# Compressed interaction network with embedding gathers and a three-layer top MLP

A Trainium2 kernel in raw Bass, and a series of changes to it. Each change is traced through the code, then its result is given.

The kernel handles 1024 samples as 16 streams of 64, and `ORDER` interleaves the three interaction layers of neighbouring streams as phases. The pool gathers embeddings into `emb`, the sync engine stores them to `scratch` and loads them back as `base` and as sixteen `rolled` chunks. In each phase the vector engine multiplies chunks by `xk_ps` into the `zd` slots and, where the plan gives it any, the pool multiplies others by `xk_sb` into the `zg` slots, while the tensor engine contracts the products into `acc` in the order of `PLAN.merged`. The scalar engine's `evacuate` copies `acc` back to `xk_ps`, `xk_sb` and `relu_ab`, the vector engine reduces `relu_ab` into `zpart`, and the tensor and scalar engines run the top MLP per pair of streams, among the items of later phases or after the last one. Every order between engines comes from counting semaphores, and each engine follows its own program order.

## The inputs

The reference program's inputs, by name, type and shape:

~~~text
dense_ctx: float32 [1024, 16]
ids: int32 [1024, 32]
tbl_0: float32 [1250, 16]
tbl_1: float32 [1000, 16]
tbl_2: float32 [1000, 16]
tbl_3: float32 [1000, 16]
tbl_4: float32 [125000, 16]
tbl_5: float32 [1250, 16]
tbl_6: float32 [12500, 16]
tbl_7: float32 [1000, 16]
tbl_8: float32 [1000, 16]
tbl_9: float32 [12500, 16]
tbl_10: float32 [1000, 16]
tbl_11: float32 [12500, 16]
tbl_12: float32 [12500, 16]
tbl_13: float32 [12500, 16]
tbl_14: float32 [1000, 16]
tbl_15: float32 [1250, 16]
tbl_16: float32 [1000, 16]
tbl_17: float32 [125000, 16]
tbl_18: float32 [1250, 16]
tbl_19: float32 [1000, 16]
tbl_20: float32 [12500, 16]
tbl_21: float32 [12500, 16]
tbl_22: float32 [12500, 16]
tbl_23: float32 [1250, 16]
tbl_24: float32 [125000, 16]
tbl_25: float32 [1000, 16]
tbl_26: float32 [125000, 16]
tbl_27: float32 [1000, 16]
tbl_28: float32 [12500, 16]
tbl_29: float32 [125000, 16]
tbl_30: float32 [1250, 16]
tbl_31: float32 [1000, 16]
W_top1: float32 [208, 512]
b_top1: float32 [512]
W_top2: float32 [512, 256]
b_top2: float32 [256]
W_top3: float32 [256, 1]
L0_rec_W0: float32 [32, 32, 64]
L0_rec_W1: float32 [32, 64, 64]
L0_rec_W2: float32 [32, 64, 64]
~~~

## The kernel

This version passes the check below.

~~~python
from contextlib import ExitStack
import numpy as np
import concourse.bass as bass
from concourse import mybir
F32 = mybir.dt.float32
I32 = mybir.dt.int32
U32 = mybir.dt.uint32
ALU = mybir.AluOpType
ACT = mybir.ActivationFunctionType
AX_X = mybir.AxisListType.X
P = 128
FIELDS = 32
DIM = 16
BATCH = 1024
MAPS = 64
SAMPLES = 64
COLS = SAMPLES * DIM
HALF = 512
SH = SAMPLES // 2
STREAMS = BATCH // SAMPLES
TB = 2 * SAMPLES
TILES = BATCH // TB
GROUPS = P // FIELDS
GATHERS = SAMPLES // GROUPS
ROWS = 2 * FIELDS
NCH = FIELDS * MAPS // P
BASES = [1, 5, 9, 13, 0, 2, 3, 4, 6, 7, 8, 10, 11, 12, 14, 15]
L0CH = 4
H1, H2 = 512, 256
DENSE = 16
ZD_ROWS = MAPS + DENSE
Y_ROW = 96
ZD_BUFS = 3
ZG_BUFS = 4
DMA_RING = 8192
CHUNKS = {(0, 0): [(4, 0)], (0, 1): [(4, 0), (10, 2)], (0, 2): [(12, 4)],
          (1, 0): [(4, 0)], (1, 1): [(14, 2)], (1, 2): [(4, 1), (8, 3)]}
CHUNKS_AT = {(0, 1): [(14, 2)], (0, 2): [(6, 1), (8, 1)], (STREAMS - 1, 2): [(12, 4)]}
ORDER = [(0, 0, 0), (0, 1, 0), (1, 0, 0), (0, 2, 0), (1, 1, 0), (0, 2, 1)]
for _t in range(1, TILES):
    ORDER += [(2 * _t - 1, 2, 0), (2 * _t, 0, 0), (2 * _t - 1, 2, 1), (2 * _t, 1, 0), (2 * _t + 1, 0, 0),
              (2 * _t, 1, 1), (2 * _t + 1, 1, 0), (2 * _t, 2, 0)]
ORDER += [(STREAMS - 1, 2, 0)]
SUMS_AFTER = [5, 5, 4]
GATHERS_FIRST = 24
GATHERS_EARLY = 8
GATHERS_AFTER = {(0, 1, 1): [3, 3], (1, 1, 0): [3, 3], (0, 2, 0): [3, 3, 2, 2], (1, 2, 0): [3], (1, 2, 1): [2, 2, 3]}
GATHERS_AFTER_AT = {(0, 1, 0): [4, 6], (0, 2, 0): [3], (1, 1, 0): [3, 4], (0, 2, 1): [4],
                    (STREAMS - 1, 2, 0): [0, 0, 0, 0]}
GATHERS_MORE = {(2 * t, 1, 1): 3 for t in range(1, 6)}
def chunks(stream, layer):
    return CHUNKS_AT.get((stream, layer), CHUNKS[stream % 2, layer])
class Plan:
    def __init__(self):
        self.dve, self.pool, self.merged = [], [], []
        nd = ng = 0
        for stream, layer, part in ORDER:
            parts = chunks(stream, layer)
            first = sum(map(sum, parts[:part]))
            split = first + parts[part][0]
            n = split + parts[part][1]
            dve = [("dve", nd + i, j, min(2, split - j)) for i, j in enumerate(range(first, split, 2))]
            pool = [("pool", ng + i, j, 1) for i, j in enumerate(range(split, n))]
            merged, taken = [], 0
            for i, item in enumerate(dve):
                merged.append(item)
                while taken < len(pool) and (taken + 1) * len(dve) <= (i + 1) * (len(pool) + 1):
                    merged.append(pool[taken])
                    taken += 1
            self.dve.append(dve)
            self.pool.append(pool)
            self.merged.append(merged + pool[taken:])
            nd += len(dve)
            ng += len(pool)
PLAN = Plan()
def last_part(q):
    stream, layer, part = ORDER[q]
    return part == len(chunks(stream, layer)) - 1
def end_of(stream, layer):
    return ORDER.index((stream, layer, len(chunks(stream, layer)) - 1))
def phases_to(stream, layer):
    return sum(last_part(q) for q in range(end_of(stream, layer) + 1))
def phase_before(stream, layer):
    if layer > 0:
        return stream, layer - 1
    return (stream - 2, 2) if stream > 1 else None
def sums_at():
    items = [(q, x) for q in range(len(ORDER)) for x in range(len(PLAN.dve[q]))]
    at = {}
    for q, (_, layer, _) in enumerate(ORDER):
        if last_part(q):
            i = items.index((q, len(PLAN.dve[q]) - 1)) + SUMS_AFTER[layer]
            at[q] = items[i] if i < len(items) else None
    return at
def evacuations(stream, layer):
    return sum(last_part(q) and ORDER[q][1] < 2 for q in range(end_of(stream, layer) + 1))
def build_cin_tower(nc, ids, dense_t, tables, w0a, w0b, w12, wtop1, btop1, wtop2, btop2, wtop3, eye, out):
    with ExitStack() as ctx:
        def sb(name, shape, dt=F32):
            return ctx.enter_context(nc.sbuf_tensor(name, shape, dt))
        def psum(name, shape):
            return ctx.enter_context(nc.psum_tensor(name, shape, F32))
        def sem(name):
            return ctx.enter_context(nc.semaphore(name))
        rolled = sb("rolled", [P, 2, NCH, COLS])
        zd = sb("zd", [P, ZD_BUFS, 2, COLS])
        zg = sb("zg", [P, ZG_BUFS, COLS])
        xk_sb = sb("xk_sb", [P, 2, COLS])
        base = sb("base", [P, COLS])
        relu_ab = sb("relu_ab", [P, 2, HALF])
        emb = sb("emb", [P, 2, GATHERS * DIM])
        ids_sb = sb("ids_sb", [P, 1 + STREAMS * GATHERS], I32)
        index = sb("index", [P, STREAMS * GATHERS], I32)
        w0 = sb("w0", [P, L0CH + 1, MAPS])
        w12_sb = sb("w12_sb", [P, 2, NCH, MAPS])
        wt1a = sb("wt1a", [P, H1])
        wt1b = sb("wt1b", [ZD_ROWS, H1])
        wt2 = sb("wt2", [P, H1 // P, H2])
        wt3 = sb("wt3", [P, H2 // P])
        bt1 = sb("bt1", [P, H1 // P])
        bt2 = sb("bt2", [P, H2 // P])
        eye_sb = sb("eye_sb", [P, P])
        zpart = sb("zpart", [P, 2, 3, 2, SH])
        z01 = sb("z01", [P, TB])
        z2d_y = sb("z2d_y", [P, BATCH])
        h1 = sb("h1", [P, H1 // P, TB])
        h2 = sb("h2", [P, H2 // P, TB])
        z2d, y_sb = z2d_y[0:ZD_ROWS, :], z2d_y[Y_ROW:Y_ROW + 1, :]
        w0rev = zg[:, 0, 0:L0CH * MAPS].rearrange("p (j k) -> p j k", k=MAPS)
        acc = psum("acc", [P, 2, HALF])
        xk_ps = psum("xk_ps", [P, 2, COLS])
        stage = psum("stage", [P, HALF])
        mlp = psum("mlp", [P, HALF])
        scratch = nc.dram_tensor("x0_scratch", [STREAMS, ROWS, COLS], F32, kind="Internal").ap()
        first_ids_in = sem("first_ids_in")
        later_ids_in = sem("later_ids_in")
        first_index = sem("first_index")
        later_index = sem("later_index")
        w0_in = sem("w0_in")
        w0_ready = sem("w0_ready")
        const_in = sem("const_in")
        const_count = 16 * 10
        gathered = [sem("gathered_a"), sem("gathered_b")]
        scratch_in = [sem("scratch_a_in"), sem("scratch_b_in")]
        base_in = sem("base_in")
        rolled_in = [[sem(f"rolled_{'ab'[s]}{j}_in") for j in range(NCH)] for s in range(2)]
        base_ps = sem("base_ps")
        squares_ready = sem("squares_ready")
        zd_ready = sem("zd_ready")
        zd_used = sem("zd_used")
        zg_ready = sem("zg_ready")
        zg_used = sem("zg_used")
        xk_ps_ready = sem("xk_ps_ready")
        xk_sb_ready = sem("xk_sb_ready")
        relu_ready = sem("relu_ready")
        reduced = sem("reduced")
        zsum_done = sem("zsum_done")
        zsum_sb = sem("zsum_sb")
        h1_done = sem("h1_done")
        h1_sb = sem("h1_sb")
        h2_done = sem("h2_done")
        h2_sb = sem("h2_sb")
        y_done = sem("y_done")
        y_ready = sem("y_ready")
        last_z01_done = sem("last_z01_done")
        last_z01_sb = sem("last_z01_sb")
        last_z2_done = sem("last_z2_done")
        last_z2_sb = sem("last_z2_sb")
        last_h1_done = sem("last_h1_done")
        last_h1_sb = sem("last_h1_sb")
        last_h2_done = sem("last_h2_done")
        last_h2_sb = sem("last_h2_sb")
        out_done = sem("out_done")
        block = ctx.enter_context(nc.Block())
        def repeated(x, w):
            return bass.AP(x.tensor, x.offset, [x.ap[0], [0, w], x.ap[-1]])
        def by_half(x):
            return x.rearrange("p (s h b) -> p s h b", s=2, h=2)
        last_h1_bank = [xk_ps[:, 0, 0:TB], xk_ps[:, 0, HALF:HALF + TB], stage[:, 0:TB], acc[:, 0, 0:TB]]
        last_h2_bank = [mlp[:, 0:TB], acc[:, 1, 0:TB]]
        last_y_bank = xk_ps[0:1, 0, 0:TB]
        @block.sync
        def _(sp):
            def store_scratch(i):
                sp.wait_ge(gathered[i % 2], 16 * GATHERS * (i // 2 + 1))
                for copy in range(2):
                    sp.dma_start(scratch[i, copy * FIELDS:(copy + 1) * FIELDS, :].rearrange(
                        "f (g c) -> (f g) c", g=GROUPS), emb[:, i % 2, :]).then_inc(scratch_in[i % 2], 16)
            def rows_from(first, i, step):
                return bass.AP(scratch.tensor, scratch.offset + (i * ROWS + first) * COLS,
                               [[COLS, FIELDS], [step * COLS, GROUPS], [1, COLS]])
            def load_stream(i):
                s = i % 2
                sp.wait_ge(scratch_in[s], 32 * (i // 2 + 1))
                if i > 0:
                    sp.wait_ge(base_ps, 2 * i)
                    sp.wait_ge(squares_ready, i)
                sp.dma_start(base[:, :], rows_from(0, i, 0)).then_inc(base_in, 16)
                user = (i - 2, 2) if i > 1 else (i, 1)
                for who, n, first, w in [x for q in range(len(ORDER)) if ORDER[q][:2] == user
                                         for x in PLAN.merged[q]]:
                    if i > 1:
                        sp.wait_ge(zd_ready if who == "dve" else zg_ready, n + 1)
                    for j in range(first, first + w):
                        sp.dma_start(rolled[:, s, j, :], rows_from(BASES[j], i, 1)).then_inc(rolled_in[s][j], 16)
            sp.dma_start(ids_sb[:, 0:1 + GATHERS], ids[:, 0:1 + GATHERS]).then_inc(first_ids_in, 16)
            sp.dma_start(ids_sb[:, 1 + GATHERS:], ids[:, 1 + GATHERS:]).then_inc(later_ids_in, 16)
            sp.dma_start(w0[:, :, :], w0a).then_inc(w0_in, 16)
            sp.dma_start(w0rev, w0b).then_inc(w0_in, 16)
            sp.dma_start(w12_sb[:, 0, :, :], w12[0]).then_inc(const_in, 16)
            sp.dma_start(w12_sb[:, 1, :, :], w12[1]).then_inc(const_in, 16)
            sp.dma_start(eye_sb[:, :], eye).then_inc(const_in, 16)
            sp.dma_start(wt1a[:, :], wtop1[0:P, :]).then_inc(const_in, 16)
            sp.dma_start(wt1b[:, :], wtop1[P:P + ZD_ROWS, :]).then_inc(const_in, 16)
            sp.dma_start(wt2[:, :, :], wtop2.rearrange("(c p) n -> p c n", p=P)).then_inc(const_in, 16)
            sp.dma_start(wt3[:, :], wtop3).then_inc(const_in, 16)
            sp.dma_start(bt1[:, :], btop1).then_inc(const_in, 16)
            sp.dma_start(bt2[:, :], btop2).then_inc(const_in, 16)
            sp.dma_start(z2d[MAPS:ZD_ROWS, :], dense_t).then_inc(const_in, 16)
            for i in range(STREAMS):
                store_scratch(i)
                load_stream(i)
            sp.wait_ge(y_ready, TILES)
            sp.dma_start(out.rearrange("b o -> o b"), y_sb[:, :]).then_inc(out_done, 16)
            sp.wait_ge(out_done, 16)
        @block.gpsimd
        def _(pool):
            def gather(g):
                i, c = g // GATHERS, g % GATHERS
                if c == 0:
                    if i == 1:
                        pool.wait_ge(later_index, 1)
                    if i > 1:
                        pool.wait_ge(scratch_in[i % 2], 32 * (i // 2))
                pool.indirect_dma_start(emb[:, i % 2, c * DIM:(c + 1) * DIM], None, tables,
                                        bass.IndirectOffsetOnAxis(index[:, g:g + 1].bitcast(U32), 0)
                                        ).then_inc(gathered[i % 2], 16)
            def product(q, n, j):
                stream, layer, _ = ORDER[q]
                s = stream % 2
                if n >= ZG_BUFS:
                    pool.wait_ge(zg_used, n - ZG_BUFS + 1)
                if layer == 1:
                    pool.wait_ge(rolled_in[s][j], 16 * (stream // 2 + 1))
                nc.gpsimd.tensor_tensor(zg[:, n % ZG_BUFS, :], rolled[:, s, j, :], xk_sb[:, s, :],
                                        ALU.mult).then_inc(zg_ready, 1)
            total = STREAMS * GATHERS
            pool.wait_ge(first_index, 1)
            done = 0
            def gathers(n):
                nonlocal done
                for g in range(done, min(total, done + n)):
                    gather(g)
                    done = g + 1
            gathers(GATHERS_FIRST)
            pool.wait_ge(zd_ready, len(PLAN.dve[0]))
            gathers(GATHERS_EARLY)
            for q, (stream, layer, part) in enumerate(ORDER):
                if PLAN.pool[q]:
                    pool.wait_ge(xk_sb_ready, 4 * evacuations(*phase_before(stream, layer)))
                for x, (_, n, j, _) in enumerate(PLAN.pool[q]):
                    product(q, n, j)
                    gathers(GATHERS_AFTER_AT.get(ORDER[q], GATHERS_AFTER.get((stream % 2, layer, part)))[x])
                gathers(GATHERS_MORE.get(ORDER[q], 0))
        @block.vector
        def _(dve):
            dve.wait_ge(first_ids_in, 16)
            nc.vector.tensor_tensor(index[:, 0:GATHERS], ids_sb[:, 1:1 + GATHERS],
                                    ids_sb[:, 0:1].to_broadcast([P, GATHERS]), ALU.add).then_inc(first_index, 1)
            dve.wait_ge(later_ids_in, 16)
            nc.vector.tensor_tensor(index[:, GATHERS:], ids_sb[:, 1 + GATHERS:],
                                    ids_sb[:, 0:1].to_broadcast([P, (STREAMS - 1) * GATHERS]),
                                    ALU.add).then_inc(later_index, 1)
            dve.wait_ge(w0_in, 32)
            nc.vector.tensor_tensor(w0[:, 0:L0CH, :], w0[:, 0:L0CH, :], w0rev,
                                    ALU.add).then_inc(w0_ready, 1)
            def reduce_d(q):
                stream, layer, _ = ORDER[q]
                s, t = stream % 2, stream // 2
                if layer == 0 and s == 0 and t > 1:
                    dve.wait_ge(zsum_done, t - 1)
                dve.wait_ge(relu_ready, phases_to(stream, layer))
                nc.vector.tensor_reduce(zpart[:, t % 2, layer, s, :],
                                        relu_ab[:, s, :].rearrange("p (b d) -> p b d", d=DIM),
                                        AX_X, ALU.add).then_inc(reduced, 1)
            sums = sums_at()
            for q, (stream, layer, _) in enumerate(ORDER):
                s = stream % 2
                if layer == 0:
                    dve.wait_ge(base_ps, 2 * (stream + 1))
                else:
                    dve.wait_ge(xk_ps_ready, 4 * evacuations(*phase_before(stream, layer)))
                for x, (_, n, j, w) in enumerate(PLAN.dve[q]):
                    if n >= ZD_BUFS:
                        dve.wait_ge(zd_used, n - ZD_BUFS + 1)
                    for c in range(j, j + w):
                        if layer == 0 or (layer == 1 and c >= L0CH):
                            dve.wait_ge(rolled_in[s][c], 16 * (stream // 2 + 1))
                    nc.vector.tensor_tensor(zd[:, n % ZD_BUFS, 0:w, :], rolled[:, s, j:j + w, :],
                                            repeated(xk_ps[:, s, :], w), ALU.mult).then_inc(zd_ready, 1)
                    for r in sums:
                        if sums[r] == (q, x):
                            reduce_d(r)
            for r in sums:
                if sums[r] is None:
                    reduce_d(r)
        @block.scalar
        def _(act):
            def base_to_ps(i):
                s = i % 2
                if i > 1:
                    act.wait_ge(zd_ready, PLAN.dve[end_of(i - 2, 2)][-1][1] + 1)
                act.wait_ge(base_in, 16 * (i + 1))
                for h in range(2):
                    nc.scalar.copy(xk_ps[:, s, h * HALF:(h + 1) * HALF],
                                   base[:, h * HALF:(h + 1) * HALF]).then_inc(base_ps, 1)
            def squares(i):
                nc.scalar.activation(xk_sb[:, i % 2, :], base[:, :], ACT.Square).then_inc(squares_ready, 1)
            def evacuate(stream, layer):
                s = stream % 2
                who, n, _, _ = PLAN.merged[end_of(stream, layer)][-1]
                act.wait_ge(zd_used if who == "dve" else zg_used, n + 1)
                if layer < 2:
                    copies = [(xk_ps, xk_ps_ready), (xk_sb, xk_sb_ready)]
                    if (s, layer) != (0, 0):
                        copies.reverse()
                    for dst, ready in copies:
                        for h in range(2):
                            for copy in range(2):
                                nc.scalar.activation(
                                    dst[copy * MAPS:(copy + 1) * MAPS, s, h * HALF:(h + 1) * HALF],
                                    acc[h * MAPS:(h + 1) * MAPS, s, :], ACT.Relu).then_inc(ready, 1)
                before = phase_before(stream, layer)
                if before is not None:
                    act.wait_ge(reduced, phases_to(*before))
                nc.scalar.activation(relu_ab[:, s, :], acc[:, s, :], ACT.Relu).then_inc(relu_ready, 1)
            def zsum_to_sb(m):
                act.wait_ge(zsum_done, m + 1)
                nc.scalar.copy(z01[:, :], mlp[:, 0:TB]).then_inc(zsum_sb, 1)
                nc.scalar.copy(z2d[0:MAPS, m * TB:(m + 1) * TB], mlp[0:MAPS, TB:2 * TB]).then_inc(zsum_sb, 1)
            def h1_to_sb(m):
                act.wait_ge(h1_done, m + 1)
                for c in range(H1 // P):
                    nc.scalar.activation(h1[:, c, :], mlp[:, c * TB:(c + 1) * TB], ACT.Relu,
                                         bias=bt1[:, c:c + 1]).then_inc(h1_sb, 1)
            def h2_to_sb(m):
                act.wait_ge(h2_done, m + 1)
                for c in range(H2 // P):
                    nc.scalar.activation(h2[:, c, :], mlp[:, c * TB:(c + 1) * TB], ACT.Relu,
                                         bias=bt2[:, c:c + 1]).then_inc(h2_sb, 1)
            def y_to_sb(m):
                act.wait_ge(y_done, m + 1)
                nc.scalar.copy(y_sb[:, m * TB:(m + 1) * TB], mlp[0:1, 0:TB]).then_inc(y_ready, 1)
            base_to_ps(0)
            squares(0)
            evacuate(0, 0)
            base_to_ps(1)
            squares(1)
            evacuate(0, 1)
            evacuate(1, 0)
            evacuate(1, 1)
            act.wait_ge(const_in, const_count)
            for t in range(1, TILES):
                a, b, m = 2 * t, 2 * t + 1, t - 1
                base_to_ps(a)
                evacuate(a - 2, 2)
                squares(a)
                evacuate(a, 0)
                base_to_ps(b)
                evacuate(b - 2, 2)
                squares(b)
                evacuate(b, 0)
                zsum_to_sb(m)
                h1_to_sb(m)
                evacuate(a, 1)
                h2_to_sb(m)
                y_to_sb(m)
                evacuate(b, 1)
            evacuate(STREAMS - 2, 2)
            evacuate(STREAMS - 1, 2)
            act.wait_ge(last_z01_done, 1)
            nc.scalar.copy(z01[:, :], stage[:, 0:TB]).then_inc(last_z01_sb, 1)
            m = TILES - 1
            act.wait_ge(last_z2_done, 1)
            nc.scalar.copy(z2d[0:MAPS, m * TB:], mlp[0:MAPS, TB:2 * TB]).then_inc(last_z2_sb, 1)
            for c in range(H1 // P):
                act.wait_ge(last_h1_done, c + 1)
                nc.scalar.activation(h1[:, c, :], last_h1_bank[c], ACT.Relu, bias=bt1[:, c:c + 1]
                                     ).then_inc(last_h1_sb, 1)
            for c in range(H2 // P):
                act.wait_ge(last_h2_done, c + 1)
                nc.scalar.activation(h2[:, c, :], last_h2_bank[c], ACT.Relu, bias=bt2[:, c:c + 1]
                                     ).then_inc(last_h2_sb, 1)
            act.wait_ge(y_done, TILES)
            nc.scalar.copy(y_sb[:, m * TB:], last_y_bank).then_inc(y_ready, 1)
        @block.tensor
        def _(pe):
            def phase(q, between={}):
                stream, layer, part = ORDER[q]
                s = stream % 2
                merged = PLAN.merged[q]
                before = phase_before(stream, layer)
                if before is not None and part == 0:
                    pe.wait_ge(relu_ready, phases_to(*before))
                for i, (who, n, j, w) in enumerate(merged):
                    pe.wait_ge(zd_ready if who == "dve" else zg_ready, n + 1)
                    for c in range(w):
                        weights = w0[:, j + c, :] if layer == 0 else w12_sb[:, layer - 1, j + c, :]
                        z = zd[:, n % ZD_BUFS, c, :] if who == "dve" else zg[:, n % ZG_BUFS, :]
                        for h in range(2):
                            end = nc.tensor.matmul(acc[h * MAPS:(h + 1) * MAPS, s, :], weights,
                                                   z[:, h * HALF:(h + 1) * HALF],
                                                   start=(j + c == 0),
                                                   stop=(i == len(merged) - 1 and c == w - 1
                                                         and last_part(q)))
                    end.then_inc(zd_used if who == "dve" else zg_used, 1)
                    if layer == 0 and i == 0:
                        pe.wait_ge(squares_ready, stream + 1)
                        for h in range(2):
                            nc.tensor.matmul(acc[h * MAPS:(h + 1) * MAPS, s, :], w0[:, L0CH, :],
                                             xk_sb[:, s, h * HALF:(h + 1) * HALF], start=False, stop=False)
                    if i in between:
                        between[i]()
            def half_sums(m, dst, layer):
                for h in range(2):
                    end = nc.tensor.matmul(by_half(dst)[:, :, h, :], eye_sb[:, h * MAPS:(h + 1) * MAPS],
                                           zpart[:, m % 2, layer, :, :], start=True, stop=True)
                return end
            def zsum(m):
                pe.wait_ge(reduced, phases_to(2 * m + 1, 2))
                if m > 0:
                    pe.wait_ge(y_ready, m)
                half_sums(m, mlp[0:MAPS, 0:TB], 0)
                half_sums(m, mlp[MAPS:P, 0:TB], 1)
                half_sums(m, mlp[0:MAPS, TB:2 * TB], 2).then_inc(zsum_done, 1)
            def mlp1(m):
                pe.wait_ge(zsum_sb, 2 * (m + 1))
                for c in range(H1 // P):
                    dst = mlp[:, c * TB:(c + 1) * TB]
                    nc.tensor.matmul(dst, wt1a[:, c * P:(c + 1) * P], z01[:, :], start=True, stop=False)
                    end = nc.tensor.matmul(dst, wt1b[:, c * P:(c + 1) * P], z2d[:, m * TB:(m + 1) * TB],
                                           start=False, stop=True)
                end.then_inc(h1_done, 1)
            def mlp2(m):
                pe.wait_ge(h1_sb, 4 * (m + 1))
                for c in range(H2 // P):
                    for k in range(H1 // P):
                        end = nc.tensor.matmul(mlp[:, c * TB:(c + 1) * TB], wt2[:, k, c * P:(c + 1) * P],
                                               h1[:, k, :], start=(k == 0), stop=(k == H1 // P - 1))
                end.then_inc(h2_done, 1)
            def mlp3(m):
                pe.wait_ge(h2_sb, 2 * (m + 1))
                for k in range(H2 // P):
                    end = nc.tensor.matmul(mlp[0:1, 0:TB], wt3[:, k:k + 1], h2[:, k, :],
                                           start=(k == 0), stop=(k == H2 // P - 1))
                end.then_inc(y_done, 1)
            pe.wait_ge(w0_ready, 1)
            pe.wait_ge(const_in, const_count)
            def last_sums():
                pe.wait_ge(reduced, phases_to(STREAMS - 1, 1))
                half_sums(TILES - 1, stage[0:MAPS, 0:TB], 0)
                half_sums(TILES - 1, stage[MAPS:P, 0:TB], 1).then_inc(last_z01_done, 1)
            for q in range(6):
                phase(q)
            for m in range(TILES - 1):
                q = 6 + 8 * m
                for x in range(5):
                    phase(q + x)
                phase(q + 5, {0: lambda: zsum(m), 4: lambda: mlp1(m)})
                phase(q + 6, {2: lambda: mlp2(m), 6: lambda: mlp3(m)})
                phase(q + 7)
            phase(len(ORDER) - 1, {6: last_sums})
            m = TILES - 1
            pe.wait_ge(last_z01_sb, 1)
            pe.wait_ge(relu_ready, phases_to(STREAMS - 2, 2))
            for c in range(H1 // P):
                nc.tensor.matmul(last_h1_bank[c], wt1a[:, c * P:(c + 1) * P], z01[:, :], start=True, stop=False)
            pe.wait_ge(y_ready, m)
            pe.wait_ge(reduced, phases_to(STREAMS - 1, 2))
            half_sums(m, mlp[0:MAPS, TB:2 * TB], 2).then_inc(last_z2_done, 1)
            pe.wait_ge(last_z2_sb, 1)
            for c in range(H1 // P):
                nc.tensor.matmul(last_h1_bank[c], wt1b[:, c * P:(c + 1) * P], z2d[:, m * TB:],
                                 start=False, stop=True).then_inc(last_h1_done, 1)
            for k in range(H1 // P):
                pe.wait_ge(last_h1_sb, k + 1)
                for c in range(H2 // P):
                    end = nc.tensor.matmul(last_h2_bank[c], wt2[:, k, c * P:(c + 1) * P], h1[:, k, :],
                                           start=(k == 0), stop=(k == H1 // P - 1))
                    if k == H1 // P - 1:
                        end.then_inc(last_h2_done, 1)
            for k in range(H2 // P):
                pe.wait_ge(last_h2_sb, k + 1)
                end = nc.tensor.matmul(last_y_bank, wt3[:, k:k + 1], h2[:, k, :],
                                       start=(k == 0), stop=(k == H2 // P - 1))
            end.then_inc(y_done, 1)
def layout(inputs):
    p = np.arange(P)
    base = np.array(BASES)
    m = (base[:, None] + p[None, :] % 4 + p[None, :] // 4) % FIELDS
    h = np.broadcast_to(p % MAPS, m.shape)
    w12 = np.stack([np.asarray(inputs[f"L0_rec_W{n}"])[m, h].transpose(1, 0, 2) for n in (1, 2)])
    W0 = np.asarray(inputs["L0_rec_W0"])
    h0 = np.broadcast_to(p // 4, m.shape)
    w0a = np.zeros((P, L0CH + 1, MAPS), np.float32)
    w0a[:, 0:L0CH] = W0[m, h0].transpose(1, 0, 2)[:, 0:L0CH]
    w0a[0:P:4, L0CH] = W0[np.arange(FIELDS), np.arange(FIELDS)]
    w0b = np.array(W0[h0, m].transpose(1, 0, 2)[:, 0:L0CH])
    w0b[3:P:4, L0CH - 1] = 0.0
    tables = [np.asarray(inputs[f"tbl_{f}"]) for f in range(FIELDS)]
    first = np.concatenate([[0], np.cumsum([len(x) for x in tables])[:-1]]).astype(np.int32)
    ids = np.asarray(inputs["ids"]).reshape(STREAMS, GROUPS, GATHERS, FIELDS).transpose(3, 1, 0, 2)
    ids = np.concatenate([np.repeat(first, GROUPS)[:, None], ids.reshape(P, STREAMS * GATHERS)], axis=1)
    return {
        "ids": ids.astype(np.int32),
        "dense_t": np.asarray(inputs["dense_ctx"]).T,
        "tables": np.concatenate(tables),
        "w0a": w0a, "w0b": w0b, "w12": w12,
        "wtop1": np.asarray(inputs["W_top1"]), "btop1": np.asarray(inputs["b_top1"]).reshape(-1, P).T,
        "wtop2": np.asarray(inputs["W_top2"]), "btop2": np.asarray(inputs["b_top2"]).reshape(-1, P).T,
        "wtop3": np.asarray(inputs["W_top3"]).reshape(-1, P).T,
        "eye": np.eye(P, dtype=np.float32),
    }
def kernel(**inputs):
    from concourse import bacc
    from concourse.bass_utils import run_bass_kernel_spmd
    arrays = {f"{k}_in": np.ascontiguousarray(v) for k, v in layout(inputs).items()}
    nc = bacc.Bacc("TRN2", target_bir_lowering=False, num_devices=1,
                   dynamic_dma_scratch_size=DMA_RING)
    aps = {k[:-3]: nc.dram_tensor(k, v.shape, mybir.dt.from_np(v.dtype), kind="ExternalInput").ap()
           for k, v in arrays.items()}
    out = nc.dram_tensor("y_out", (BATCH, 1), F32, kind="ExternalOutput").ap()
    build_cin_tower(nc, out=out, **aps)
    r = run_bass_kernel_spmd(nc, [arrays], core_ids=[0])
    return r.results[0]["y_out"]
~~~

## The check

Each version is built for the chip and then run in the instruction-level simulator with its race detector on. The run must end, and the outputs must be finite and agree with the reference within bounds. A version can fail by a data race (a PSUM bank conflict among them), a semaphore race, a deadlock, NaN or inf, wrong values, a read of memory that it has not written, or a refusal by the build. The simulator fills memory that was never written with NaN and refuses most reads of bytes that still belong to an earlier tile.

## Change 1, to the kernel above

~~~diff
--- before.py
+++ after.py
@@ -321,10 +321,7 @@
                 who, n, _, _ = PLAN.merged[end_of(stream, layer)][-1]
                 act.wait_ge(zd_used if who == "dve" else zg_used, n + 1)
                 if layer < 2:
-                    copies = [(xk_ps, xk_ps_ready), (xk_sb, xk_sb_ready)]
-                    if (s, layer) != (0, 0):
-                        copies.reverse()
-                    for dst, ready in copies:
+                    for dst, ready in ((xk_ps, xk_ps_ready), (xk_sb, xk_sb_ready)):
                         for h in range(2):
                             for copy in range(2):
                                 nc.scalar.activation(
@@ -469,7 +466,7 @@
                 phase(q + 5, {0: lambda: zsum(m), 4: lambda: mlp1(m)})
                 phase(q + 6, {2: lambda: mlp2(m), 6: lambda: mlp3(m)})
                 phase(q + 7)
-            phase(len(ORDER) - 1, {6: last_sums})
+            phase(len(ORDER) - 1, {10: last_sums})
             m = TILES - 1
             pe.wait_ge(last_z01_sb, 1)
             pe.wait_ge(relu_ready, phases_to(STREAMS - 2, 2))
~~~

The change makes `evacuate` fill `xk_ps` before `xk_sb` in every phase below layer 2 and moves the `last_sums` hook of the final phase from index 6 to index 10. Two things are to be checked: whether each reader of `xk_ps` and `xk_sb` waits on that buffer's own semaphore, and whether the final phase's `merged` list reaches the index at which `last_sums` is called.

`evacuate` adds to `xk_ps_ready` only with a write to `xk_ps`, and to `xk_sb_ready` only with a write to `xk_sb`, four times each: two values of `h` by two of `copy`. In layers 1 and 2 the vector engine reads `xk_ps` behind `4 * evacuations(...)` of the first, and the pool reads `xk_sb` behind the same multiple of the second. Layer 0 uses `base_ps` and `squares_ready`. No wait stands between the eight copies, so their order is free.

The last entry of `ORDER` is (15, 2, 0), with chunks `(STREAMS - 1, 2): [(12, 4)]`. Twelve vector chunks in pairs give 6 items and the pool gives 4, so `merged` has 10 items and `i` runs from 0 to 9. `if i in between` never meets 10, and `last_sums` is never called.

Only `last_sums` adds to `last_z01_done`. The scalar engine stops at `act.wait_ge(last_z01_done, 1)`, before the copy that adds to `last_z01_sb`. The tensor engine stops at `pe.wait_ge(last_z01_sb, 1)`, so the last `y_done` and `y_ready` never come, and the sync engine never leaves `sp.wait_ge(y_ready, TILES)`.

Verdict: it deadlocks.

Result: the version deadlocked.

~~~text
DeadlockException: Deadlock detected!
simulate(): machine quiescent with 14 timeline(s) still parked — deadlock:
  Core 0: ACT is stuck at I-3064 (TensorCopy, kernel.py:379): last_z01_done (Sem162) is 0 and must be >= 1. Nothing found on this core adds to it.
  Core 0: SP is stuck at I-572 (DMACopy, kernel.py:224): y_ready (Sem161) is 7 and must be >= 8. ACT I-3080 (TensorCopy, kernel.py:392) would add 1, but comes 8 instructions after I-3064, where
~~~

## Change 2, to the kernel above

~~~diff
--- before.py
+++ after.py
@@ -45,7 +45,7 @@
 GATHERS_FIRST = 24
 GATHERS_EARLY = 8
 GATHERS_AFTER = {(0, 1, 1): [3, 3], (1, 1, 0): [3, 3], (0, 2, 0): [3, 3, 2, 2], (1, 2, 0): [3], (1, 2, 1): [2, 2, 3]}
-GATHERS_AFTER_AT = {(0, 1, 0): [4, 6], (0, 2, 0): [3], (1, 1, 0): [3, 4], (0, 2, 1): [4],
+GATHERS_AFTER_AT = {(0, 1, 0): [4, 7], (0, 2, 0): [3], (1, 1, 0): [3, 4], (0, 2, 1): [7],
                     (STREAMS - 1, 2, 0): [0, 0, 0, 0]}
 GATHERS_MORE = {(2 * t, 1, 1): 3 for t in range(1, 6)}
 def chunks(stream, layer):
@@ -59,7 +59,8 @@
             first = sum(map(sum, parts[:part]))
             split = first + parts[part][0]
             n = split + parts[part][1]
-            dve = [("dve", nd + i, j, min(2, split - j)) for i, j in enumerate(range(first, split, 2))]
+            step = 1 if (stream, layer) == (0, 0) else 2
+            dve = [("dve", nd + i, j, min(step, split - j)) for i, j in enumerate(range(first, split, step))]
             pool = [("pool", ng + i, j, 1) for i, j in enumerate(range(split, n))]
             merged, taken = [], 0
             for i, item in enumerate(dve):
@@ -103,7 +104,7 @@
         def sem(name):
             return ctx.enter_context(nc.semaphore(name))
         rolled = sb("rolled", [P, 2, NCH, COLS])
-        zd = sb("zd", [P, ZD_BUFS, 2, COLS])
+        zd = sb("zd", [P, ZD_BUFS+9, 2, COLS])
         zg = sb("zg", [P, ZG_BUFS, COLS])
         xk_sb = sb("xk_sb", [P, 2, COLS])
         base = sb("base", [P, COLS])
@@ -193,12 +194,15 @@
                 s = i % 2
                 sp.wait_ge(scratch_in[s], 32 * (i // 2 + 1))
                 if i > 0:
-                    sp.wait_ge(base_ps, 2 * i)
+                    if i == 1:
+                        sp.wait_ge(zd_ready, len(PLAN.dve[0]))
+                    else:
+                        sp.wait_ge(base_ps, 2 * (i - 1))
                     sp.wait_ge(squares_ready, i)
                 sp.dma_start(base[:, :], rows_from(0, i, 0)).then_inc(base_in, 16)
                 user = (i - 2, 2) if i > 1 else (i, 1)
-                for who, n, first, w in [x for q in range(len(ORDER)) if ORDER[q][:2] == user
-                                         for x in PLAN.merged[q]]:
+                items = [x for q in range(len(ORDER)) if ORDER[q][:2] == user for x in PLAN.merged[q]]
+                for who, n, first, w in sorted(items, key=lambda item: item[2] >= L0CH):
                     if i > 1:
                         sp.wait_ge(zd_ready if who == "dve" else zg_ready, n + 1)
                     for j in range(first, first + w):
@@ -286,8 +290,10 @@
             sums = sums_at()
             for q, (stream, layer, _) in enumerate(ORDER):
                 s = stream % 2
-                if layer == 0:
-                    dve.wait_ge(base_ps, 2 * (stream + 1))
+                if q == 0:
+                    dve.wait_ge(base_in, 16)
+                elif layer == 0:
+                    dve.wait_ge(base_ps, 2 * stream)
                 else:
                     dve.wait_ge(xk_ps_ready, 4 * evacuations(*phase_before(stream, layer)))
                 for x, (_, n, j, w) in enumerate(PLAN.dve[q]):
@@ -296,11 +302,17 @@
                     for c in range(j, j + w):
                         if layer == 0 or (layer == 1 and c >= L0CH):
                             dve.wait_ge(rolled_in[s][c], 16 * (stream // 2 + 1))
+                    layer_in = base[:, :] if q == 0 else xk_ps[:, s, :]
                     nc.vector.tensor_tensor(zd[:, n % ZD_BUFS, 0:w, :], rolled[:, s, j:j + w, :],
-                                            repeated(xk_ps[:, s, :], w), ALU.mult).then_inc(zd_ready, 1)
+                                            repeated(layer_in, w), ALU.mult).then_inc(zd_ready, 1)
                     for r in sums:
                         if sums[r] == (q, x):
                             reduce_d(r)
+                if q == 0:
+                    dve.wait_ge(zd_used, len(PLAN.dve[0]))
+                    for copy in range(2):
+                        nc.vector.tensor_scalar_max(xk_ps[copy * MAPS:(copy + 1) * MAPS, s, HALF:],
+                                                    acc[MAPS:P, s, :], 0.0).then_inc(xk_ps_ready, 1)
             for r in sums:
                 if sums[r] is None:
                     reduce_d(r)
@@ -326,6 +338,10 @@
                         copies.reverse()
                     for dst, ready in copies:
                         for h in range(2):
+                            if (stream, layer, h) == (0, 0, 1):
+                                if dst is xk_ps:
+                                    continue
+                                act.wait_ge(xk_ps_ready, 4)
                             for copy in range(2):
                                 nc.scalar.activation(
                                     dst[copy * MAPS:(copy + 1) * MAPS, s, h * HALF:(h + 1) * HALF],
@@ -351,7 +367,7 @@
             def y_to_sb(m):
                 act.wait_ge(y_done, m + 1)
                 nc.scalar.copy(y_sb[:, m * TB:(m + 1) * TB], mlp[0:1, 0:TB]).then_inc(y_ready, 1)
-            base_to_ps(0)
+            act.wait_ge(base_in, 16)
             squares(0)
             evacuate(0, 0)
             base_to_ps(1)
~~~

The change feeds stream 0's first products from `base`, shares its first evacuation between two engines, changes the waits of `load_stream`, raises two gather counts and allocates `zd` with `ZD_BUFS+9` slots. Two things are to be checked: whether the enlarged `zd` fits in SBUF beside the other tensors, and whether `xk_ps_ready` reaches 4 only once both halves of stream 0's `xk_ps` are written.

`rolled` is `[P, 2, NCH, COLS]` with 16 chunks of 1024 columns: 2 x 16 x 1024 x 4 bytes is 128 KiB in each partition. The next tensor, `zd`, is now `[P, ZD_BUFS+9, 2, COLS]`: twelve slots of 8 KiB, or 96 KiB. Both stay open in `ctx` for the whole kernel. The Trainium skill, page "SBUF — State Buffer", gives a partition 224 KiB and takes the DMA descriptor scratch out of it; here `dynamic_dma_scratch_size=DMA_RING` asks for 8,192 bytes.

The two tensors alone make exactly 224 KiB. With the scratch reserved, `zd` has no place beside `rolled`, and `zg`, `xk_sb` and all later tensors are still to come. The products still index `n % ZD_BUFS`, so nine slots would stay idle, but an allocation is sized by its shape.

For `xk_ps_ready`, the scalar engine adds 2 with the `h` = 0 copies and skips `h` = 1 by `continue`; the vector engine adds 2 with its `tensor_scalar_max` writes. A count of 4 needs all four, so that place holds. The build stops at the allocation of `zd`.

Verdict: the build refuses it.

Result: the version was refused by the build.

~~~text
AssertionError: ran out of SBUF while allocating tensor zd (dt.float32[128, 12, 2, 1024]); need 98304B, have 89952B (base=139392, top=229344)
  line 549, in kernel: build_cin_tower(nc, out=out, **aps)
  line 107, in build_cin_tower: zd = sb("zd", [P, ZD_BUFS+9, 2, COLS])
  line 101, in sb: return ctx.enter_context(nc.sbuf_tensor(name, shape, dt))
~~~

## Change 3, to the kernel above

~~~diff
--- before.py
+++ after.py
@@ -321,10 +321,7 @@
                 who, n, _, _ = PLAN.merged[end_of(stream, layer)][-1]
                 act.wait_ge(zd_used if who == "dve" else zg_used, n + 1)
                 if layer < 2:
-                    copies = [(xk_ps, xk_ps_ready), (xk_sb, xk_sb_ready)]
-                    if (s, layer) != (0, 0):
-                        copies.reverse()
-                    for dst, ready in copies:
+                    for dst, ready in ((xk_ps, xk_ps_ready), (xk_sb, xk_sb_ready)):
                         for h in range(2):
                             for copy in range(2):
                                 nc.scalar.activation(
~~~

The change drops the reversal in `evacuate`, so every phase below layer 2 copies to `xk_ps` first and to `xk_sb` second. Two things are to be checked: whether every reader of `xk_ps` and `xk_sb` waits on that buffer's own semaphore for the full count, and whether all earlier readers of both buffers have finished before `evacuate` overwrites them.

Each of the four writes to `xk_ps` adds one to `xk_ps_ready`, and each of the four to `xk_sb` adds one to `xk_sb_ready`. `evacuations` counts finished phases below layer 2 in `ORDER`: (0, 0), (0, 1), (1, 0), (1, 1), then (a, 0), (b, 0), (a, 1), (b, 1) per pair. The scalar engine calls `evacuate` in that sequence. The vector engine's wait for four per evacuation on `xk_ps_ready`, and the pool's on `xk_sb_ready`, therefore cover every write to the buffer that each reads. Neither takes one count as proof of the other buffer.

Before any copy, `evacuate` waits for `zd_used` or `zg_used` to pass the last item of `PLAN.merged[end_of(stream, layer)]`. The tensor engine reaches that item after waiting for `zd_ready` or `zg_ready` of every item of that stream and layer, so the vector and pool reads are over. In layer 0 it also reads `xk_sb` for the squares, after item 0. The Trainium skill, page "TensorE: Matmul & The Clock Gate", states that matmuls complete in program order, so that read is over too. Both buffers are free whichever is written first.

Verdict: it passes the check.

Result: the version passed the check.

## Change 4, to the kernel above

~~~diff
--- before.py
+++ after.py
@@ -30,22 +30,23 @@
 DENSE = 16
 ZD_ROWS = MAPS + DENSE
 Y_ROW = 96
+ZSUM_COPIES = 6
 ZD_BUFS = 3
 ZG_BUFS = 4
 DMA_RING = 8192
 CHUNKS = {(0, 0): [(4, 0)], (0, 1): [(4, 0), (10, 2)], (0, 2): [(12, 4)],
-          (1, 0): [(4, 0)], (1, 1): [(14, 2)], (1, 2): [(4, 1), (8, 3)]}
+          (1, 0): [(4, 0)], (1, 1): [(14, 2)], (1, 2): [(4, 1), (9, 2)]}
 CHUNKS_AT = {(0, 1): [(14, 2)], (0, 2): [(6, 1), (8, 1)], (STREAMS - 1, 2): [(12, 4)]}
 ORDER = [(0, 0, 0), (0, 1, 0), (1, 0, 0), (0, 2, 0), (1, 1, 0), (0, 2, 1)]
 for _t in range(1, TILES):
     ORDER += [(2 * _t - 1, 2, 0), (2 * _t, 0, 0), (2 * _t - 1, 2, 1), (2 * _t, 1, 0), (2 * _t + 1, 0, 0),
               (2 * _t, 1, 1), (2 * _t + 1, 1, 0), (2 * _t, 2, 0)]
 ORDER += [(STREAMS - 1, 2, 0)]
-SUMS_AFTER = [5, 5, 4]
+SUMS_AFTER = {0: 5, 1: 5, 2: 4}
 GATHERS_FIRST = 24
 GATHERS_EARLY = 8
-GATHERS_AFTER = {(0, 1, 1): [3, 3], (1, 1, 0): [3, 3], (0, 2, 0): [3, 3, 2, 2], (1, 2, 0): [3], (1, 2, 1): [2, 2, 3]}
-GATHERS_AFTER_AT = {(0, 1, 0): [4, 6], (0, 2, 0): [3], (1, 1, 0): [3, 4], (0, 2, 1): [4],
+GATHERS_AFTER = {(0, 1, 1): [3, 3], (1, 1, 0): [3, 3], (0, 2, 0): [3, 3, 2, 2], (1, 2, 0): [3], (1, 2, 1): [3, 4]}
+GATHERS_AFTER_AT = {(0, 1, 0): [4, 7], (0, 2, 0): [3], (1, 1, 0): [3, 4], (0, 2, 1): [7],
                     (STREAMS - 1, 2, 0): [0, 0, 0, 0]}
 GATHERS_MORE = {(2 * t, 1, 1): 3 for t in range(1, 6)}
 def chunks(stream, layer):
@@ -59,7 +60,8 @@
             first = sum(map(sum, parts[:part]))
             split = first + parts[part][0]
             n = split + parts[part][1]
-            dve = [("dve", nd + i, j, min(2, split - j)) for i, j in enumerate(range(first, split, 2))]
+            step = 1 if (stream, layer) == (0, 0) else 2
+            dve = [("dve", nd + i, j, min(step, split - j)) for i, j in enumerate(range(first, split, step))]
             pool = [("pool", ng + i, j, 1) for i, j in enumerate(range(split, n))]
             merged, taken = [], 0
             for i, item in enumerate(dve):
@@ -103,7 +105,7 @@
         def sem(name):
             return ctx.enter_context(nc.semaphore(name))
         rolled = sb("rolled", [P, 2, NCH, COLS])
-        zd = sb("zd", [P, ZD_BUFS, 2, COLS])
+        zd = sb("zd", [P, ZD_BUFS+9, 2, COLS])
         zg = sb("zg", [P, ZG_BUFS, COLS])
         xk_sb = sb("xk_sb", [P, 2, COLS])
         base = sb("base", [P, COLS])
@@ -193,12 +195,15 @@
                 s = i % 2
                 sp.wait_ge(scratch_in[s], 32 * (i // 2 + 1))
                 if i > 0:
-                    sp.wait_ge(base_ps, 2 * i)
+                    if i == 1:
+                        sp.wait_ge(zd_ready, len(PLAN.dve[0]))
+                    else:
+                        sp.wait_ge(base_ps, 2 * (i - 1))
                     sp.wait_ge(squares_ready, i)
                 sp.dma_start(base[:, :], rows_from(0, i, 0)).then_inc(base_in, 16)
                 user = (i - 2, 2) if i > 1 else (i, 1)
-                for who, n, first, w in [x for q in range(len(ORDER)) if ORDER[q][:2] == user
-                                         for x in PLAN.merged[q]]:
+                items = [x for q in range(len(ORDER)) if ORDER[q][:2] == user for x in PLAN.merged[q]]
+                for who, n, first, w in sorted(items, key=lambda item: item[2] >= L0CH):
                     if i > 1:
                         sp.wait_ge(zd_ready if who == "dve" else zg_ready, n + 1)
                     for j in range(first, first + w):
@@ -286,8 +291,10 @@
             sums = sums_at()
             for q, (stream, layer, _) in enumerate(ORDER):
                 s = stream % 2
-                if layer == 0:
-                    dve.wait_ge(base_ps, 2 * (stream + 1))
+                if q == 0:
+                    dve.wait_ge(base_in, 16)
+                elif layer == 0:
+                    dve.wait_ge(base_ps, 2 * stream)
                 else:
                     dve.wait_ge(xk_ps_ready, 4 * evacuations(*phase_before(stream, layer)))
                 for x, (_, n, j, w) in enumerate(PLAN.dve[q]):
@@ -296,11 +303,17 @@
                     for c in range(j, j + w):
                         if layer == 0 or (layer == 1 and c >= L0CH):
                             dve.wait_ge(rolled_in[s][c], 16 * (stream // 2 + 1))
+                    layer_in = base[:, :] if q == 0 else xk_ps[:, s, :]
                     nc.vector.tensor_tensor(zd[:, n % ZD_BUFS, 0:w, :], rolled[:, s, j:j + w, :],
-                                            repeated(xk_ps[:, s, :], w), ALU.mult).then_inc(zd_ready, 1)
+                                            repeated(layer_in, w), ALU.mult).then_inc(zd_ready, 1)
                     for r in sums:
                         if sums[r] == (q, x):
                             reduce_d(r)
+                if q == 0:
+                    dve.wait_ge(zd_used, len(PLAN.dve[0]))
+                    for copy in range(2):
+                        nc.vector.tensor_scalar_max(xk_ps[copy * MAPS:(copy + 1) * MAPS, s, HALF:],
+                                                    acc[MAPS:P, s, :], 0.0).then_inc(xk_ps_ready, 1)
             for r in sums:
                 if sums[r] is None:
                     reduce_d(r)
@@ -326,6 +339,10 @@
                         copies.reverse()
                     for dst, ready in copies:
                         for h in range(2):
+                            if (stream, layer, h) == (0, 0, 1):
+                                if dst is xk_ps:
+                                    continue
+                                act.wait_ge(xk_ps_ready, 4)
                             for copy in range(2):
                                 nc.scalar.activation(
                                     dst[copy * MAPS:(copy + 1) * MAPS, s, h * HALF:(h + 1) * HALF],
@@ -351,7 +368,7 @@
             def y_to_sb(m):
                 act.wait_ge(y_done, m + 1)
                 nc.scalar.copy(y_sb[:, m * TB:(m + 1) * TB], mlp[0:1, 0:TB]).then_inc(y_ready, 1)
-            base_to_ps(0)
+            act.wait_ge(base_in, 16)
             squares(0)
             evacuate(0, 0)
             base_to_ps(1)
~~~

The change reworks stream 0's start around `base`, allocates nine more `zd` slots, gives one more layer 2 chunk of most odd streams to the vector engine, and adjusts gather counts and constants. Two things are to be checked: whether the new `CHUNKS` entry and its `GATHERS_AFTER` list agree in length and cover all sixteen chunks, and whether the SBUF tensors still fit with the larger `zd`.

The new entry `(1, 2): [(4, 1), (9, 2)]` gives part 0 vector chunks 0 to 3 and pool chunk 4. Part 1 has `first` = 5, `split` = 14 and `n` = 16: vector items start at 5, 7, 9, 11 and 13, the last of width 1, and the pool takes 14 and 15. All sixteen chunks appear once. `(1, 2, 0): [3]` has one entry for one pool item and `(1, 2, 1): [3, 4]` two for two. `SUMS_AFTER` holds the same values by layer, and `ZSUM_COPIES` is not read. That place holds.

A `zd` slot is 2 x 1024 x 4 = 8,192 bytes, so `ZD_BUFS+9` slots take 98,304 bytes of each partition. `rolled`, allocated just before and still held, takes 2 x 16 x 1024 x 4 = 131,072, and `DMA_RING` sets aside 8,192 for descriptors. The Trainium skill, page "SBUF — State Buffer", puts a partition at 224 KiB, 229,376 bytes. At most 90,112 remain when `zd` is allocated, which is 8,192 short, and twenty-one more tensors would follow. The build refuses `zd`.

Verdict: the build refuses it.

Result: the version was refused by the build.

~~~text
AssertionError: ran out of SBUF while allocating tensor zd (dt.float32[128, 12, 2, 1024]); need 98304B, have 89952B (base=139392, top=229344)
  line 550, in kernel: build_cin_tower(nc, out=out, **aps)
  line 108, in build_cin_tower: zd = sb("zd", [P, ZD_BUFS+9, 2, COLS])
  line 102, in sb: return ctx.enter_context(nc.sbuf_tensor(name, shape, dt))
~~~
